# A change to a kernel

A Trainium2 kernel in Tile. Each change is traced through the code before it is run; then its result is given, and at the end why.

## The reference

~~~python
import numpy as np
import jax
import jax.numpy as jnp
def _softmax(x, axis=-1):
    return jax.nn.softmax(x, axis=axis)
def _gelu(x):
    return jax.nn.gelu(x, approximate=True)
def _silu(x):
    return jax.nn.silu(x)
def _sigmoid(x):
    return jax.nn.sigmoid(x)
def _layernorm(x, axis=-1, eps=1e-05):
    m = jnp.mean(x, axis=axis, keepdims=True)
    v = jnp.var(x, axis=axis, keepdims=True)
    return (x - m) / jnp.sqrt(v + eps)
def _scatter_add(tgt, idx, src, axis=0):
    return tgt.at[idx].add(src)
def _segment_sum(src, seg, n):
    return jax.ops.segment_sum(src, seg, n)
kernel_name = 'mk_xattn_seq_d1_seqx_r2_da25b8'
def setup_inputs(seed: int=0):
    np.random.seed(seed)
    _w = jnp.asarray
    def _rec_inputs():
        import jax
        import jax.numpy as jnp
        _rk = jax.random.key(seed)
        x = -0.0002928 + 1 * jax.random.normal(jax.random.fold_in(_rk, 1), (4, 2048, 512), jnp.float32)
        _lenS = 2048 - jax.random.randint(jax.random.fold_in(_rk, 7), (4,), 0, max(1, 2048 // 4) + 1, jnp.int32)
        _lenS2 = 77 - jax.random.randint(jax.random.fold_in(_rk, 8), (4,), 0, max(1, 77 // 4) + 1, jnp.int32)
        _ctx_1024P = jax.random.normal(jax.random.fold_in(_rk, 11), (4, 16, 512), jnp.float32)
        _ctx_1024c = jax.random.dirichlet(jax.random.fold_in(_rk, 511), 0.3 * jnp.ones((16,), jnp.float32), (4, 77))
        _ctx_1024t = jnp.einsum('bsk,bkd->bsd', _ctx_1024c, _ctx_1024P)
        _ctx_1024t = _ctx_1024t * jax.lax.rsqrt(jnp.mean(jnp.square(_ctx_1024t)) + 1e-12) * 0.953939
        ctx_1024 = -1.39393e-06 + 0.999914 * (_ctx_1024t + 0.3 * jax.random.normal(jax.random.fold_in(_rk, 611), (4, 77, 512), jnp.float32))
        _validS = jnp.arange(2048)[None, :] < _lenS[:, None]
        _validS2 = jnp.arange(77)[None, :] < _lenS2[:, None]
        _causal = jnp.tril(jnp.ones((2048, 2048), dtype=bool))
        mask_BxSxS2_bk1 = jnp.broadcast_to(_validS2[:, None, :], (4, 2048, 77))
        return (x, ctx_1024, mask_BxSxS2_bk1)
    x, ctx_1024, mask_BxSxS2_bk1 = _rec_inputs()
    def _L0_xattn_setup():
        import jax, jax.numpy as jnp
        import numpy as np
        B, S, D, H = (2, 1024, 512, 16)
        HD = D // H
        EPS = 1e-05
        key = jax.random.key(seed)
        ks = jax.random.split(key, 9)
        q = jax.random.normal(ks[0], (B, S, D), dtype=jnp.float32)
        k = jax.random.normal(ks[1], (B, S, D), dtype=jnp.float32)
        v = jax.random.normal(ks[2], (B, S, D), dtype=jnp.float32)
        sc = 1.0 / np.sqrt(D)
        wq = jax.random.normal(ks[3], (D, D), dtype=jnp.float32) * sc
        wk = jax.random.normal(ks[4], (D, D), dtype=jnp.float32) * sc
        wv = jax.random.normal(ks[5], (D, D), dtype=jnp.float32) * sc
        wo = jax.random.normal(ks[6], (D, D), dtype=jnp.float32) * sc
        gamma = jnp.ones((D,), dtype=jnp.float32)
        beta = jnp.zeros((D,), dtype=jnp.float32)
        causal = ~jnp.tril(jnp.ones((S, S), dtype=bool))
        mask = jnp.broadcast_to(causal, (B, S, S))
        return {'q': q, 'k': k, 'v': v, 'wq': wq, 'wk': wk, 'wv': wv, 'wo': wo, 'gamma': gamma, 'beta': beta, 'mask': mask}
    _L0_xattn_all = _L0_xattn_setup()
    _L0_xattn_in = {k: v for k, v in _L0_xattn_all.items() if k in ('wq', 'wk', 'wv', 'wo', 'gamma', 'beta')}
    del _L0_xattn_all
    return {'x': x, 'ctx_1024': ctx_1024, 'mask_BxSxS2_bk1': mask_BxSxS2_bk1, 'L0_xattn_wq': _L0_xattn_in['wq'], 'L0_xattn_wk': _L0_xattn_in['wk'], 'L0_xattn_wv': _L0_xattn_in['wv'], 'L0_xattn_wo': _L0_xattn_in['wo'], 'L0_xattn_gamma': _L0_xattn_in['gamma'], 'L0_xattn_beta': _L0_xattn_in['beta']}
def reference(x, ctx_1024, mask_BxSxS2_bk1, L0_xattn_wq, L0_xattn_wk, L0_xattn_wv, L0_xattn_wo, L0_xattn_gamma, L0_xattn_beta):
    import jax
    import jax.numpy as jnp
    def _L0_xattn_ref(q, k, v, wq, wk, wv, wo, gamma, beta, mask):
        import jax, jax.numpy as jnp
        import numpy as np
        B, S, D, H = (2, 1024, 512, 16)
        HD = D // H
        EPS = 1e-05
        Bq, Lq, _ = q.shape
        Lk = k.shape[1]
        qs = (q @ wq).reshape(Bq, Lq, H, HD).transpose(0, 2, 1, 3)
        ks_ = (k @ wk).reshape(Bq, Lk, H, HD).transpose(0, 2, 1, 3)
        vs = (v @ wv).reshape(Bq, Lk, H, HD).transpose(0, 2, 1, 3)
        scores = jnp.einsum('bhqd,bhkd->bhqk', qs, ks_) / jnp.sqrt(jnp.float32(HD))
        scores = jnp.where(mask[:, None, :, :], -jnp.inf, scores)
        attn_w = jax.nn.softmax(scores, axis=-1)
        attn = jnp.einsum('bhqk,bhkd->bhqd', attn_w, vs)
        attn = attn.transpose(0, 2, 1, 3).reshape(Bq, Lq, H * HD)
        out = attn @ wo + q
        mu = jnp.mean(out, axis=-1, keepdims=True)
        var = jnp.mean((out - mu) ** 2, axis=-1, keepdims=True)
        return (out - mu) / jnp.sqrt(var + EPS) * gamma + beta
    x = _L0_xattn_ref(x, ctx_1024, ctx_1024, L0_xattn_wq, L0_xattn_wk, L0_xattn_wv, L0_xattn_wo, L0_xattn_gamma, L0_xattn_beta, mask_BxSxS2_bk1)
    return x
_drawn_inputs = setup_inputs
def setup_inputs(seed=0):
    import zlib
    import numpy as np
    out = dict(_drawn_inputs(seed))
    spreads = {'L0_xattn_gamma': (1.0, 0.2), 'L0_xattn_beta': (0.0, 0.1)}
    factors = {}
    for name, (base, spread) in spreads.items():
        noise = np.random.default_rng([zlib.crc32(name.encode()), seed]).standard_normal(out[name].shape)
        drawn = base * np.exp(spread * noise) if base else spread * noise
        out[name] = jnp.asarray(drawn.astype(out[name].dtype))
    for name, factor in factors.items():
        out[name] = (out[name] * factor).astype(out[name].dtype)
    return out
~~~

## The kernel

This version passes the check below.

~~~python
import contextlib
from contextlib import ExitStack
import concourse.bass as bass
import concourse.tile as tile
from concourse import mybir
from concourse._compat import with_exitstack
F32 = mybir.dt.float32
F32R = mybir.dt.float32r
BF16 = mybir.dt.bfloat16
U8 = mybir.dt.uint8
AF = mybir.ActivationFunctionType
ALU = mybir.AluOpType
AX = mybir.AxisListType
PSUM = bass.MemoryType.PSUM
P = 128
D = 512
H = 16
HD = 32
NK = 77
TAIL_K = 19
NK2 = NK + TAIL_K
NP = H // 2
PW = 160
GH = 4
NG = H // GH
HEADS = [GH * g + j for j in range(GH) for g in range(NG)]
NC_D = D // P
BLK = 256
GRP = 2 * BLK
MASKED = -3.0e38
CEIL = 2.9e38
EPS = 1.0e-5
WARM = 8
NPB = 3
KSCALE = 1.0 / HD**0.5
LATE = 48
CUT = 27
JOIN = 6
HALVES = [slice(0, D // 2), slice(D // 2, D)]
PAIR = """
k-7 q4 S T1.30 D b-3.0 a-3.1 T0.1 b-3.1 T0.3 T1.11 i4 e0.1 T1.10 j4 T1.31 T0.2 O-6 g5 e1.11 O-5 L e0.3 f-7 T0.0 t-1
e0.2 T1.14 Q5 +-6 T1.3 +-5 x-4 e0.0 r0 B T1.1 e1.15 n0 Q6 x-3 s-6 e1.10 e1.1 w-7 e1.14 V-2 e1.3 s-5 q5 k-8 f-8 P-1
t0 w-8 r1 a-2.0 n1
"""
JOINT = """ a24.1 b24.0 b24.1 """
ORDER = """
S54 T54.3 i31 e54.3 T54.0 O49 q58 e54.0 k47 T54.2 T54.1 +49 t53 S55 T55.0 T55.1 Q59 f47 x50 x52 T55.3 e54.2 T55.2
e54.1 j31 r54 n54 O48 q59 s49 P26.9s +48 S56 e55.0 P26.4s e55.2 e55.1 e55.3 T56.1 T56.0 P26.6g P26.0s V25 T56.2 x51
r55 a25.0 a25.1 t54 e56.1 S57 e56.2 T56.3 T57.2 Q62 P26.2g P26.8s n55 e56.3 T57.1 Q60 t55 u49 b25.0 e56.0 P26.3g Q63
e57.1 p49 e57.2 T57.3 T57.0 r56 w47 s48 b25.1 P26.5s x59 e57.3 x53 S58 P26.10s P26.7g P27.7g q62 e57.0 k46 n56 q60
P27.0s q63 u48 p48 T58.1 T58.2 P26.1s P27.1s P26.11s T58.3 e58.1 r57 t56 P27.11s n57 Q61 P27.6s f46 e58.2 T58.0 V26
q61 a26.1 t57 a26.0 x55 f48 e58.0 S59 P27.2s T59.2 P27.5s e58.3 T59.3 e59.3 P27.3s P28.4g P27.8s T59.0 O51 b26.0
P28.11g T59.1 P27.9s +51 P28.6g r58 e59.2 P28.5g O50 P27.10s b26.1 s51 e59.1 P27.4s n58 S60 Y0 u51 +50 P28.0s x57
e59.0 P28.7g P28.10s V27 T60.0 T60.1 a27.0 T60.2 a27.1 T60.3 e60.1 r59 t58 w46 P28.3s P28.9s S61 n59 O52 P28.1s
e60.3 b27.0 s50 T61.0 T61.3 t59 f49 u50 e61.0 e61.3 T61.2 b27.1 T61.1 O53 P28.8s P29.1g P29.9g e61.2 O54 S62 +52
e61.1 +53 s52 x54 r61 P28.2s V28 +54 P29.7g e60.2 x62 T62.1 T62.2 O55 p50 n61 e60.0 T62.3 x56 P29.4s r60 n60 T62.0
t61 v51 M0 P29.8s a28.0 a28.1 b28.1 b28.0 f50 t60 +55 O57 e62.2 P29.6s e62.1 P29.5s P29.10s +57 P30.6g P29.3s
P29.11s k51 P29.2s P29.0s P30.10s P30.1s e62.0 e62.3 u52 v52 S63 V29 P30.2s T63.0 P30.9s P30.5g s53 P30.7g P30.11a
s55 T63.1 r62 a29.1 P30.4s T63.3 P30.0s e63.0 P30.3s n62 b29.1 T63.2 O56 a29.0 b29.0 e63.1 I54 u53 e63.3 P30.8s s57
h63.0 y55 t62 +56 f51 O59 u55 e63.2 x58 O58 x60 k52 m63.0 y54 V30 h63.1 m63.1 I56 U62.7s U62.6s +59 J56 a30.1 u56
U62.4s U62.8s R63.0 U62.9s x61 U62.11s s59 y57 a30.0 u57 +58 u59 b30.1 b30.0 U62.5s z57 R63.1 y53 J54 R63.3 U62.1s
U62.0a R63.2 w48 E63.0a f52 w51 s58 U62.10s O60 U62.3s +60 w50 O61 U62.2a w52 y58 X63 M1 z53 E63.1a v56 v59 s60 z55
+61 y60 E63.2a u54 W62 u58 k56 E63.3a w49 w57 u60 z54 k59 c62 w54 I61 J61 W63 f56 z58 c63 d62 y61 w53 z60 w55 u61
f59 O62 w56 d63 z61 +62 s62 y62 w58 w61 w59 O63 u62 s63 z62 w60 y63 u63 w62 z63 w63
"""
@with_exitstack
def xattn_layernorm(
    ctx: ExitStack,
    tc: tile.TileContext,
    x: bass.AP,
    xT: bass.AP,
    xT0: bass.AP,
    ctxT: bass.AP,
    mask: bass.AP,
    wq: bass.AP,
    wk: bass.AP,
    wv: bass.AP,
    wo: bass.AP,
    gamma: bass.AP,
    beta: bass.AP,
    out: bass.AP,
):
    nc = tc.nc
    NB = mask.shape[0]
    TPB = mask.shape[2]
    NT = NB * TPB
    NBLK = NT // 2
    ctx.enter_context(tc.manual_schedule())
    const = ctx.enter_context(tc.tile_pool(name="const", bufs=1))
    sb = ctx.enter_context(tc.tile_pool(name="sb", bufs=2))
    ps = ctx.enter_context(tc.tile_pool(name="ps", bufs=8, space=PSUM))
    ring, kept, rows, summed = [], set(), {}, set()
    held = {}
    def bank(name):
        while len(ring) % 8 in kept:
            ring.append(ring[-8])
        ring.append(ring[-8] if kept else ps.tile([P, 512], F32, tag="mm", name=name))
        return ring[-1]
    def keep(k):
        rows[k] = bank(f"row_{k}")
        kept.add((len(ring) - 1) % 8)
        nc.scalar.copy(rows[k], (gam, bet)[k])
    const.tile([P, 96], F32, name="pad")
    wqh = const.tile([P, NC_D, D], F32R, name="wqh")
    wql = const.tile([P, NC_D, D], F32R, name="wql")
    woh = const.tile([P, NC_D, D], F32R, name="woh")
    wol = const.tile([P, NC_D, D], F32R, name="wol")
    kct = const.tile([P, NG, NB, NK2], F32, name="kct")
    vsb = const.tile([NK2, NB, D], F32, name="vsb")
    gam = const.tile([P, D], F32, name="gam")
    bet = const.tile([P, D], F32, name="bet")
    small = const.tile([P, 128], F32, name="small")
    ident = const.tile([P, D // 2], F32, name="ident")
    warm = ident.bitcast(BF16)
    ident = ident[:, :P]
    unit = ident.bitcast(F32R)
    mhalf, mneg, gates, meps = small[:, 0:2], small[:, 2:4], small[:, 4:5], small[:, 5:7]
    mcol = small[:, None, 7:8]
    last_st = small[:, 8:20].rearrange("p (n s) -> p n s", n=2)
    pbuf = [const.tile([P, NP, PW], F32, name=f"pbuf{i}") for i in range(NPB)]
    vm = small[:NK2, 64:128].rearrange("p (a r) -> p a r", a=2)
    stage_a = sb.tile([P, 2, NC_D, D], F32, tag="PT", name="stage_a")
    stage_b = sb.tile([P, 2, NC_D, D], F32, tag="PT", name="stage_b")
    ctx_f = sb.tile([P, NC_D, NB, NK2], F32, tag="B0", bufs=1, name="ctx_f")
    ctx_h = sb.tile([P, NC_D, NB, P], F32R, tag="B1", bufs=1, name="ctx_h")
    wvh = [sb.tile([P, D], F32R, tag="o", bufs=8, name=f"wvh{c}") for c in range(NC_D)]
    wv2 = [sb.tile([P, 2, D], F32R, tag=t, name=f"wvl{t}") for t in ("AH", "AL")]
    wvl = [wv2[c // 2][:, c % 2] for c in range(NC_D)]
    ctx_2 = [sb.tile([P, 2, NB, P], F32R, tag=t, name=f"ctx_l{t}") for t in ("AH", "AL")]
    ctx_s = [[ctx_h[:, c], ctx_2[c // 2][:, c % 2]] for c in range(NC_D)]
    def wview(w, c):
        return w[c * P : (c + 1) * P, :]
    def split(hi, lo, src):
        nc.scalar.copy(hi, src)
        nc.vector.tensor_tensor(lo, src, hi.bitcast(F32), ALU.subtract)
    def slot(h):
        g, j = divmod(h, GH)
        return 2 * (NG * (j // 2) + g) + j % 2
    def keys_of(h):
        return slice(TAIL_K, NK2) if h % 2 == 0 else slice(0, NK)
    fx, gx, qd, qp, bat, pts = {}, {}, {}, {}, {}, {}
    scs, nmax, sums, bts, at, pas = {}, {}, {}, {}, {}, {}
    od, pos, mvs, rns, vd, ris, ends, flips = {}, {}, {}, {}, {}, {}, {}, {}
    def load_xT(g, c):
        fx[g, c] = sb.tile([P, 2, GRP], F32, tag="xtf", name=f"xtf_{g}_{c}")
        nc.sync.dma_start(fx[g, c], xT[g, :, c : c + 2])
    def cast_xT(g, c):
        if g not in gx:
            gx[g] = [sb.tile([P, NC_D, GRP], F32R, tag=t, name=f"{t}_{g}") for t in ("xth", "xtl")]
        nc.scalar.copy(gx[g][0][:, c : c + 2], fx[g, c])
    def split_xT(g, c):
        h, l = (a[:, c : c + 2] for a in gx[g])
        nc.gpsimd.tensor_tensor(l, fx.pop((g, c)), h.bitcast(F32), ALU.subtract)
    def q_rows(pq, m, g, rs):
        h, l = gx[g]
        n = 0
        for c in range(NC_D):
            for w, r in ((wqh, h), (wqh, l), (wql, h)):
                wc = w[:, c, m * P : (m + 1) * P]
                if n == 6 and m % 2 and g > JOIN // 4 + 1:
                    for cols in HALVES:
                        nc.tensor.matmul(pq[:, cols], wc, r[:, c, cols], start=False, stop=False)
                else:
                    nc.tensor.matmul(pq, wc, r[:, c, rs], start=(n == 0), stop=(n == 11))
                n += 1
    def q_visit(g, m):
        if g not in qd:
            qd[g] = sb.tile([P, NG, GRP], F32, tag="q", name=f"q_{g}")
        pq = qp[g, m] = bank(f"pq_{g}_{m}")
        if g:
            q_rows(pq, m, g, slice(0, GRP))
        else:
            for i in range(2):
                q_rows(pq[:, i * BLK : (i + 1) * BLK], m + i, 0, slice(BLK, GRP))
    def q_evac(g, m):
        pq = qp.pop((g, m))
        if g:
            nc.vector.tensor_copy(qd[g][:, m, :], pq)
        else:
            nc.vector.tensor_copy(qd[0][:, m : m + 2, BLK:], pq.rearrange("p (m r) -> p m r", m=2))
    def keys_part(pks, m, cs):
        for c in cs:
            n = 0
            for w, i in ((woh, 0), (woh, 1), (wol, 0)):
                nc.tensor.matmul(
                    pks[m][:, : NB * (NK + 1)],
                    w[:, c, m * P : (m + 1) * P],
                    ctx_s[c][i][:, :, : NK + 1],
                    start=(c == 0 and n == 0),
                    stop=(c == NC_D - 1 and n == 2),
                )
                n += 1
    def keys_evac(pks, m):
        for i, eng in ((m, nc.scalar), (m + 1, nc.vector)):
            pk = pks[i][:, : NB * (NK + 1)].rearrange("p (b k) -> p b k", b=NB)[:, :, :NK]
            for dst, src in ((kct[:, i, :, TAIL_K:], pk), (kct[:, i, :, :TAIL_K], pk[:, :, NK - TAIL_K :])):
                if eng is nc.scalar:
                    eng.activation(dst, src, AF.Copy, scale=KSCALE)
                else:
                    eng.tensor_scalar(dst, src, KSCALE, None, ALU.mult)
    def value_rows():
        vi = sb.tile([NK2, 2, 32], F32, tag="o", bufs=8, name="vi")
        for q0 in range(0, NK2, 32):
            for a, (z0, z1) in enumerate(((NK, NK2), (NK - TAIL_K, NK))):
                nc.vector.memset(vi[q0 : q0 + 32, a], 1.0)
                lo, hi = max(z0, q0), min(z1, q0 + 32)
                if lo < hi:
                    nc.vector.memset(vi[q0 : q0 + 32, a, lo - q0 : hi - q0], 0.0)
        nc.vector.transpose(vm, vi)
    def deal_last():
        for a in (ctx_h, *ctx_2):
            dealt = a[:, :, NB - 1, :NK2].rearrange("p c (r k) -> p c r k", k=32)
            nc.scalar.copy(a[:, :, : NB - 1, NK2:], dealt.bitcast(F32))
    def values(r):
        pv = bank(f"pv_{r}")
        n = 0
        for c in range(NC_D):
            for i, v in ((0, wvh), (0, wvl), (1, wvh)):
                nc.tensor.matmul(pv, ctx_s[c][i][:, r, :], v[c], start=(n == 0), stop=(n == 11))
                n += 1
        vd[r] = pv
    def values_evac(r):
        pv = vd.pop(r)
        for b, p0, k0, n in ((r, 0, 0, NK2), (NB - 1, NK2, 32 * r, 32)):
            src, dst = (a.rearrange("p (q a d) -> p q a d", a=2, d=HD) for a in (pv[p0 : p0 + n], vsb[k0 : k0 + n, b]))
            rows_of = vm[k0 : k0 + n, :, 0][:, None, :, None].to_broadcast((n, NP, 2, HD))
            nc.vector.tensor_tensor(dst, src, rows_of, ALU.mult)
    def load_wv():
        for c in range(NC_D):
            nc.sync.dma_start(stage_b[:, 0, c], wview(wv, c))
            nc.gpsimd.dma_start(wvh[c], wview(wv, c))
    def gate(src):
        nc.gpsimd.tensor_copy(gates, src)
    def split_wv():
        for c in range(NC_D):
            nc.vector.tensor_tensor(wvl[c], stage_b[:, 0, c], wvh[c].bitcast(F32), ALU.subtract)
    def load_wo():
        for c in range(NC_D):
            nc.sync.dma_start(stage_b[:, 1, c], wview(wo, c))
        nc.gpsimd.dma_start(woh, wo.rearrange("(c p) e -> p c e", p=P))
        nc.sync.dma_start(gam, gamma.to_broadcast((P, D)))
        nc.sync.dma_start(bet, beta.to_broadcast((P, D)))
    def split_wo(c):
        nc.gpsimd.tensor_tensor(wol[:, c], stage_b[:, 1, c], woh[:, c].bitcast(F32), ALU.subtract)
    def load_mask(b):
        m8 = sb.tile([P, TPB, NK2], U8, tag="m8", bufs=1, name=f"m8_{b}")
        nc.sync.dma_start(m8, mask[b])
        mb = sb.tile([P, TPB, NK2], BF16, tag="mb", name=f"mb_{b}")
        bat[b] = (mb, m8)
    def mask_bias(b, ts=slice(0, TPB)):
        mb, m8 = bat[b]
        nc.vector.tensor_scalar(mb[:, ts], m8[:, ts], MASKED, None, ALU.mult)
    def mask_quarter(b, i):
        mb, m8 = bat[b]
        ts = slice(i * TPB // 4, (i + 1) * TPB // 4)
        nc.vector.tensor_tensor(mb[:, ts], m8[:, ts], mcol.to_broadcast((P, TPB // 4, NK2)), ALU.mult)
    def scores(t):
        nmax[t] = sb.tile([P, H], F32, tag="nm", bufs=3, name=f"nm_{t}")
        sums[t] = sb.tile([P, H], F32, tag="sum", bufs=3, name=f"sum_{t}")
        sc = [bank(f"sc_{t}_{j}") for j in range(GH)]
        scs[t] = {(g, j): sc[j][:, g * NK : (g + 1) * NK] for g in range(NG) for j in range(GH)}
        for g in range(NG):
            for half in range(0, P, P // 2):
                for j in range(GH):
                    score(t, g, j, half, P // 2)
    def score(t, g, j, r0, n):
        q = slice(HD * j, HD * (j + 1))
        at = (t % 4) * P + r0
        nc.tensor.matmul(
            scs[t][g, j][r0 : r0 + n],
            qd[t // 4][q, g, at : at + n],
            kct[q, g, t // TPB, keys_of(j)],
            start=True,
            stop=True,
        )
    def scores_pair(b):
        for t in (2 * b, 2 * b + 1):
            nmax[t] = sb.tile([P, H], F32, tag="nm", bufs=3, name=f"nm_{t}")
            sums[t] = sb.tile([P, H], F32, tag="sum", bufs=3, name=f"sum_{t}")
            scs[t] = {}
        own = [bank(f"sc_{b}_{j}") for j in range(GH)]
        both = [bank(f"sc_{b}_{j}") for j in ("e", "f")]
        units = []
        for j in range(GH):
            mine = [(2 * b, g) for g in range(NG)] + [(2 * b + 1, g) for g in range(NG)]
            for i, (t, g) in enumerate(mine):
                bk, at = (own[j], i) if i < 6 else (both[j // 2], 2 * (j % 2) + i - 6)
                scs[t][g, j] = bk[:, at * NK : (at + 1) * NK]
            units.append(mine[6:] + mine[:6] if j % 2 == 0 else mine)
        for i in range(6):
            for half in range(0, P, P // 2):
                for j in range(GH):
                    score(*units[j][i], j, half, P // 2)
        held[b] = units
    def scores_rest(b):
        units = held.pop(b)
        for i in (6, 7):
            for js in ((0, 2), (3, 1)):
                for half in range(0, P, P // 2):
                    for j in js:
                        score(*units[j][i], j, half, P // 2)
    def maxima(t, lo, hi):
        pb = pbuf[t % NPB]
        mb = bat[t // TPB][0]
        nm = nmax[t]
        for h in HEADS[lo:hi]:
            g, j = divmod(h, GH)
            i = slot(h)
            nc.vector.tensor_tensor_reduce(
                pb[:, i // 2, (i % 2) * NK : (i % 2 + 1) * NK],
                scs[t][g, j],
                mb[:, t % TPB, keys_of(h)],
                -1.0,
                CEIL,
                ALU.add,
                ALU.min,
                accum_out=nm[:, i : i + 1],
            )
    def exps(t, lo, hi):
        pb = pbuf[t % NPB]
        for i in map(slot, HEADS[lo:hi]):
            p = pb[:, i // 2, (i % 2) * NK : (i % 2 + 1) * NK]
            nc.scalar.activation(
                p, p, AF.Exp, bias=nmax[t][:, i : i + 1], scale=-1.0, accum_out=sums[t][:, i : i + 1]
            )
    def recip(t):
        ris[t] = sb.tile([P, H], F32, tag="ri", bufs=3, name=f"ri_{t}")
        nc.vector.reciprocal(ris[t], sums[t])
    def normalise(t):
        pv = pbuf[t % NPB][:, :, : 2 * NK].rearrange("p q (a k) -> p q a k", a=2)
        rv = ris[t].rearrange("p (q a) -> p q a", a=2)[:, :, :, None]
        nc.gpsimd.tensor_tensor(pv, pv, rv.to_broadcast((P, NP, 2, NK)), ALU.mult)
    def half_view(ap, r):
        return ap[:, r * H // 2 : (r + 1) * H // 2]
    def recip_half(t, r):
        if t not in ris:
            ris[t] = sb.tile([P, H], F32, tag="ri", bufs=3, name=f"ri_{t}")
        nc.vector.reciprocal(half_view(ris[t], r), half_view(sums[t], r))
    def normalise_half(t, r):
        pv = pbuf[t % NPB][:, r * NG : (r + 1) * NG, : 2 * NK].rearrange("p q (a k) -> p q a k", a=2)
        rv = half_view(ris[t], r).rearrange("p (q a) -> p q a", a=2)[:, :, :, None]
        nc.gpsimd.tensor_tensor(pv, pv, rv.to_broadcast((P, NG, 2, NK)), ALU.mult)
    def transp(t):
        b, tt = divmod(t, 2)
        if b not in bts:
            bts[b] = sb.tile([P, 5, 2 * NP * 32], F32, tag=f"B{b % 2}", bufs=1, name=f"B_{b}")
        if b < NBLK - 1:
            bt = bts[b].rearrange("p c (q t r) -> p c q t r", q=NP, t=2)[:, :, :, tt, :]
        else:
            bt = bts[b].rearrange("p c (t q r) -> p c q t r", q=NP, t=2)[:, :, :, tt, :]
        nc.vector.transpose(
            bt.rearrange("p c q r -> p q c r"),
            pbuf[t % NPB].rearrange("p q (c r) -> p q c r", c=5),
        )
    def regroup_part(b, n, queue, cols=slice(0, 2 * NP * 32)):
        if b not in pts:
            pts[b] = sb.tile([P, 4, 2, 2 * NP * 32], F32, tag="PT", name=f"PT_{b}")
        c, i = divmod(n, 4)
        bt = bts[b][32 * i : 32 * i + 32, :, cols]
        src = bt[:, 2:3].to_broadcast((32, 2, cols.stop - cols.start)) if c == 2 else bt[:, c : c + 4 : 3]
        queue.dma_start(pts[b][32 * c : 32 * c + 32, i, :, cols], src)
    def regroup(b):
        for n in range(12):
            regroup_part(b, n, nc.sync)
    def regroup_tile(t, n, queue):
        tt = t % 2
        regroup_part(t // 2, n, queue, slice(tt * NP * 32, (tt + 1) * NP * 32))
    def flip(t, i):
        pr = flips[t, i] = bank(f"pr_{t}_{i}")
        for k in range(GH):
            q, a = divmod(GH * i + k, 2)
            nc.tensor.transpose(pr[:NK, k * P : (k + 1) * P], pbuf[t % NPB][:, q, a * NK : (a + 1) * NK], ident)
    def flipped(t):
        b, tt = divmod(t, 2)
        if b not in pts:
            pts[b] = sb.tile([P, 4, 2, 2 * NP * 32], F32, tag="PT", name=f"PT_{b}")
        return pts[b].rearrange("p i a (t x r) -> p (i a) t x r", t=2, r=P)[:NK, :, tt]
    def flip_evac(t, i, copy):
        rows_of = flips[t, i][:NK].rearrange("p (q a r) -> p q a r", q=2, a=2)
        copy(flipped(t)[:, 2 * i : 2 * i + 2], rows_of)
    def av(b):
        pt = pts[b].rearrange("p i a (q t r) -> p i a q t r", q=NP, t=2)
        for i in range(2):
            pas[b, i] = bank(f"pa_{b}_{i}")
        for g in range(NG):
            for j in range(GH):
                h = g * GH + j
                nc.tensor.matmul(
                    pas[b, g // 2][HD * j : HD * (j + 1), (g % 2) * BLK : (g % 2 + 1) * BLK],
                    vsb[:, 2 * b // TPB, HD * h : HD * (h + 1)],
                    pt[:NK2, :, h % 2, slot(h) // 2].rearrange("p i t r -> p t i r"),
                    start=True,
                    stop=True,
                )
    def av_flipped(t):
        b, tt = divmod(t, 2)
        pas[b, tt] = bank(f"pa_{b}_{tt}")
        turned = spare(NG - 1)[:NK]
        for g in range(NG):
            for j in range(GH):
                h = g * GH + j
                nc.tensor.matmul(
                    pas[b, tt][HD * j : HD * (j + 1), g * P : (g + 1) * P],
                    (turned if h % 2 else vsb[:NK, NB - 1])[:, HD * h : HD * (h + 1)],
                    flipped(t)[:, slot(h) // 2, slot(h) % 2],
                    start=True,
                    stop=True,
                )
    def av_tile(t):
        if (t, 0) in flips:
            av_flipped(t)
            return
        b, tt = divmod(t, 2)
        pt = pts[b].rearrange("p i a (t q r) -> p i a t q r", q=NP, t=2)
        pas[b, tt] = bank(f"pa_{b}_{tt}")
        for g in range(NG):
            for j in range(GH):
                h = g * GH + j
                nc.tensor.matmul(
                    pas[b, tt][HD * j : HD * (j + 1), g * P : (g + 1) * P],
                    vsb[:, t // TPB, HD * h : HD * (h + 1)],
                    pt[:NK2, :, h % 2, tt, slot(h) // 2],
                    start=True,
                    stop=True,
                )
    def at_part(b, k, i, by_tile):
        if by_tile:
            return at[b][k][:, :, i * P : (i + 1) * P], pas[b, i].rearrange("p (m r) -> p m r", m=NG)
        return at[b][k][:, 2 * i : 2 * i + 2], pas[b, i].rearrange("p (m r) -> p m r", m=2)
    def av_hi(b, i, by_tile=False):
        if b not in at:
            at[b] = [sb.tile([P, NG, BLK], F32R, tag=t, name=f"{t}_{b}") for t in ("AH", "AL")]
        nc.scalar.copy(*at_part(b, 0, i, by_tile))
    def av_lo(b, i, by_tile=False):
        hv, pv = at_part(b, 0, i, by_tile)
        nc.vector.tensor_tensor(at_part(b, 1, i, by_tile)[0], pv, hv.bitcast(F32), ALU.subtract)
    def place(t):
        if t < NT - 8:
            od[t] = sb.tile([P, D], F32, tag="o", bufs=8, name=f"o_{t}")
        elif t < NT - 4:
            if 0 not in ends:
                ends[0] = sb.tile([P, NC_D, GRP], F32R, tag="xth", name="o_end").bitcast(F32)
            od[t] = ends[0][:, t % 4]
        else:
            if t // 2 not in ends:
                ends[t // 2] = sb.tile([P, 2, GRP], F32, tag="xtf", name=f"o_end_{t}")
            od[t] = ends[t // 2][:, t % 2]
    def load_x(t):
        place(t)
        nc.sync.dma_start(od[t], x[t * P : (t + 1) * P, :])
    def resid(t):
        pos[t] = bank(f"po_{t}")
        if t < NT - 4:
            nc.tensor.matmul(pos[t], ident, od[t], start=True, stop=False)
            return
        place(t)
        for c in range(NC_D):
            for n, part in enumerate(gx[t // 4]):
                rows_t = part[:, c, t % 4 * P : (t % 4 + 1) * P]
                nc.tensor.matmul(pos[t][:, c * P : (c + 1) * P], rows_t, unit, start=(c == 0 and n == 0), stop=False)
    def o_proj(t):
        b, tt = divmod(t, 2)
        rs = slice(tt * P, tt * P + P)
        ah, al = at[b]
        first = t not in pos
        if first:
            pos[t] = bank(f"po_{t}")
        prods = [(n == 2, c, a, w) for c in range(NC_D) for n, (a, w) in enumerate(((ah, woh), (ah, wol), (al, woh)))]
        if t >= 2 * CUT:
            prods.sort(key=lambda p: p[0])
        halves = [slice(0, D)] if t < NT - 1 else HALVES
        for cols in halves:
            for n, (_, c, a, w) in enumerate(prods):
                go = first and n == 0 and cols.start == 0
                done = n == 11 and cols.stop == D
                nc.tensor.matmul(pos[t][:, cols], a[:, c, rs], w[:, c, cols], start=go, stop=done)
    def residual(t):
        nc.vector.tensor_tensor(od[t], pos.pop(t), od[t], ALU.add)
    def moments(t):
        b, tt = divmod(t, 2)
        st = sb.tile([P, 6], F32, tag="st", bufs=3, name=f"st_{t}")
        nc.vector.bn_stats(st, od[t])
        if tt == 0:
            mvs[b] = sb.tile([P, 2, 2], F32, tag="mv", bufs=3, name=f"mv_{b}")
            rns[b] = sb.tile([P, 2, 2], F32, tag="rn", bufs=3, name=f"rn_{b}")
        mv, rn = mvs[b], rns[b]
        nc.vector.bn_aggr(mv[:, tt, :], st)
        if tt == 1:
            nc.gpsimd.tensor_tensor(rn[:, 0, :], mv[:, :, 1], meps, ALU.add)
            nc.gpsimd.tensor_tensor(rn[:, 0, :], rn[:, 0, :], mhalf, ALU.pow)
            nc.gpsimd.tensor_tensor(rn[:, 1, :], mv[:, :, 0], rn[:, 0, :], ALU.mult)
            nc.gpsimd.tensor_tensor(rn[:, 1, :], rn[:, 1, :], mneg, ALU.mult)
    def scale(t):
        o = od[t]
        tt = t % 2
        rn = rns[t // 2]
        nc.scalar.activation(o, o, AF.Identity, bias=rn[:, 1, tt : tt + 1], scale=rn[:, 0, tt : tt + 1])
    def affine(t):
        o = od[t]
        nc.gpsimd.tensor_tensor(o, o, gam, ALU.mult)
        nc.gpsimd.tensor_tensor(o, o, bet, ALU.add)
    def store(t):
        nc.sync.dma_start(out[t * P : (t + 1) * P, :], od.pop(t))
    def moments_one(t):
        if t < NT - 1:
            st = sb.tile([P, 6], F32, tag="st", bufs=3, name=f"st_{t}")
            nc.vector.bn_stats(st, pos.get(t, od[t]))
        else:
            st = last_st
            for n, cols in enumerate(HALVES):
                nc.vector.bn_stats(st[:, n], pos.get(t, od[t])[:, cols])
        mvs[t, 1] = sb.tile([P, 4], F32, tag="mvt", bufs=64 - LATE, name=f"mvt_{t}")
        nc.vector.bn_aggr(mvs[t, 1][:, :2], st)
    def spare(i):
        if "spare" not in ends:
            ends["spare"] = sb.tile([P, NG, GRP], F32, tag="q", name="spare")
        return ends["spare"][:, i]
    def turn_values():
        v = spare(NG - 1)
        nc.sync.dma_start(v[:TAIL_K], vsb[NK:, NB - 1])
        nc.sync.dma_start(v[TAIL_K:NK], vsb[: NK - TAIL_K, NB - 1])
    def act_mean(t):
        mvs[t, 1] = sb.tile([P, 4], F32, tag="mvt", bufs=64 - LATE, name=f"mvt_{t}")
        nc.scalar.activation(
            spare(t % (NG - 1)), pos.get(t, od[t]), AF.Identity, scale=1.0 / D, accum_out=mvs[t, 1][:, 0:1]
        )
    def act_squares(t):
        mv = mvs[t, 1]
        nc.scalar.activation(
            spare(t % (NG - 1)), pos.get(t, od[t]), AF.Square, bias=mv[:, 0:1], scale=-1.0, accum_out=mv[:, 1:2]
        )
        summed.add(t)
    def rsqrt_one(t):
        mv = mvs[t, 1]
        if t in summed:
            nc.gpsimd.tensor_scalar(mv[:, 2:3], mv[:, 1:2], 1.0 / D, meps[:, :1], ALU.mult, ALU.add)
        else:
            nc.gpsimd.tensor_tensor(mv[:, 2:3], mv[:, 1:2], meps[:, :1], ALU.add)
        nc.gpsimd.tensor_tensor(mv[:, 2:3], mv[:, 2:3], mhalf[:, :1], ALU.pow)
    def bias_one(t):
        mv = mvs[t, 1]
        nc.gpsimd.tensor_tensor(mv[:, 3:4], mv[:, 0:1], mv[:, 2:3], ALU.mult)
        nc.gpsimd.tensor_tensor(mv[:, 3:4], mv[:, 3:4], mneg[:, :1], ALU.mult)
    def scale_one(t):
        mv = mvs[t, 1]
        nc.scalar.activation(od[t], pos.pop(t, od[t]), AF.Identity, bias=mv[:, 3:4], scale=mv[:, 2:3])
    def pool_scale(t):
        mv = mvs[t, 1]
        nc.gpsimd.tensor_scalar(od[t], od[t], mv[:, 0:1], mv[:, 2:3], ALU.subtract, ALU.mult)
    def stretch(t):
        nc.scalar.activation(od[t], od[t], AF.Identity, scale=mvs[t, 1][:, 2:3])
    def shift(t):
        nc.gpsimd.tensor_tensor(od[t], od[t], bet, ALU.add)
    def centre(t):
        row = gam if t in pos else rows.get(0, gam)
        nc.vector.scalar_tensor_tensor(od[t], pos.pop(t, od[t]), mvs[t, 1][:, 0:1], row, ALU.subtract, ALU.mult)
    def finish_last(t):
        for cols, queue in zip(HALVES, (nc.sync, nc.scalar)):
            o = od[t][:, cols]
            nc.vector.scalar_tensor_tensor(o, o, mvs[t, 1][:, 2:3], rows.get(1, bet)[:, cols], ALU.mult, ALU.add)
            queue.dma_start(out[t * P : (t + 1) * P, cols], o)
    def finish(t):
        nc.vector.scalar_tensor_tensor(od[t], od[t], mvs[t, 1][:, 2:3], rows.get(1, bet), ALU.mult, ALU.add)
    nc.gpsimd.memset(ident[:, : P // 2], 0.0)
    nc.gpsimd.memset(mhalf, -0.5)
    nc.gpsimd.memset(mneg, -1.0)
    nc.gpsimd.memset(meps, EPS)
    nc.gpsimd.memset(mcol, MASKED)
    for pb in pbuf:
        nc.gpsimd.memset(pb[:, :, 2 * NK :], 0.0)
    pw = bank("pw")
    for i in range(WARM):
        nc.tensor.matmul(pw, warm[:, :P], warm[:, None, :P].to_broadcast((P, 4, P)), start=True, stop=True)
    for i in range(18):
        nc.tensor.matmul(pw[:, :32], warm[:, :P], warm[:, :32], start=True, stop=True)
    for c in range(0, NC_D, 2):
        fx[0, c] = sb.tile([P, 2, GRP], F32, tag="xtf", name=f"xtf_0_{c}")
    gx[0] = [sb.tile([P, NC_D, GRP], F32R, tag=t, name=f"{t}_0") for t in ("xth", "xtl")]
    qd[0] = sb.tile([P, NG, GRP], F32, tag="q", name="q_0")
    x0h, x0l = (a[:, :, :BLK] for a in gx[0])
    f0 = {c: fx[0, c].rearrange("p c r -> p (c r)").rearrange("p (h c r) -> p h c r", h=2, c=2) for c in (0, 2)}
    for c in range(0, NC_D, 2):
        nc.sync.dma_start(f0[c][:, 0], xT0[0, :, c : c + 2])
        (nc.sync if c else nc.scalar).dma_start(stage_a[:, 0, c], wview(wq, c))
        nc.sync.dma_start(stage_a[:, 0, c + 1], wview(wq, c + 1))
    for c in range(NC_D):
        if c % 2 == 0:
            nc.sync.dma_start(ctx_f[:, c : c + 2], ctxT[:, c : c + 2])
        nc.sync.dma_start(stage_a[:, 1, c], wview(wk, c))
    load_mask(0)
    for c in range(0, NC_D, 2):
        nc.sync.dma_start(f0[c][:, 1], xT0[1, :, c : c + 2])
    value_rows()
    pq0 = [bank(f"pq_0_{m}") for m in range(NG)]
    for c in range(NC_D):
        if c == 0:
            nc.vector.tensor_copy(wqh[:, 0], stage_a[:, 0, 0])
        split(x0h[:, c], x0l[:, c], f0[c // 2 * 2][:, 0, c % 2])
        if c == 0:
            nc.vector.tensor_tensor(wql[:, 0], stage_a[:, 0, 0], wqh[:, 0].bitcast(F32), ALU.subtract)
        else:
            split(wqh[:, c], wql[:, c], stage_a[:, 0, c])
        for n, (w, r) in enumerate(((wqh, x0h), (wqh, x0l), (wql, x0h))):
            for m in range(NG):
                nc.tensor.matmul(
                    pq0[m][:, :BLK],
                    w[:, c, m * P : (m + 1) * P],
                    r[:, c, :],
                    start=(c == 0 and n == 0),
                    stop=(c == NC_D - 1 and n == 2),
                )
    for c in range(NC_D):
        split(ctx_s[c][0][:, :, :NK2], ctx_s[c][1][:, :, :NK2], ctx_f[:, c])
        split(woh[:, c], wol[:, c], stage_a[:, 1, c])
    for m in range(0, NG, 2):
        nc.scalar.copy(qd[0][:, m, :BLK], pq0[m][:, :BLK])
        nc.vector.tensor_copy(qd[0][:, m + 1, :BLK], pq0[m + 1][:, :BLK])
    pks = [bank(f"pk_{m}") for m in range(NG)]
    for c in range(NC_D):
        for m in range(NG):
            keys_part(pks, m, (c,))
    for c in range(0, NC_D, 2):
        split(*(a[:, c : c + 2, BLK:] for a in gx[0]), f0[c][:, 1])
    deal_last()
    q_visit(0, 0)
    mask_bias(0, slice(0, TPB // 2))
    gate(stage_a[:, 1, NC_D - 1, D - 1 :])
    load_wv()
    for m in range(0, NG, 2):
        keys_evac(pks, m)
    for c in range(0, NC_D, 2):
        fx[1, c] = stage_a[:, 0, c : c + 2]
        nc.sync.dma_start(fx[1, c], xT[1, :, c : c + 2])
    for c in range(0, NC_D, 2):
        load_xT(2, c)
    NGRP = NT // 4
    early = {0: [(0, 2)], 1: [(1, 0), (1, 1)], 2: [(1, 2), (1, 3)], 3: [], 4: [(2, 0), (2, 1)]}
    casts = {0: [(1, 0), (1, 2)], 2: [(2, 0), (2, 2)]}
    def visits(u):
        return early[u] if u in early else [divmod(u + 5, 4)] * (u + 5 < 4 * NGRP)
    def pieces(u):
        return casts.get(u) or [((u + 8) // 4, u % 4)] * (u + 8 < 4 * NGRP)
    evac = [(0, 0)]
    for u in range(0, JOIN, 2):
        n = u // 2
        m, k = divmod(u, TPB)
        for q in pieces(u + 2):
            if u >= 4:
                load_xT(*q)
        for t in (u - 4, u - 3):
            if t >= 0:
                load_x(t)
        scores(u)
        maxima(u, 0, H // 2)
        if u == 2:
            recip(1)
            normalise(1)
            split_wo(0)
            split_wo(1)
        for q in evac:
            q_evac(*q)
        maxima(u, H // 2, H)
        for q in pieces(u):
            cast_xT(*q)
        exps(u, 0, H)
        for q in pieces(u):
            split_xT(*q)
        if u == 0:
            mask_bias(0, slice(TPB // 2, TPB))
        if u >= 6:
            o_proj(u - 6)
        for v in {2: (0,)}.get(u, ()):
            values(v)
        for q in visits(u):
            q_visit(*q)
        if u >= 6:
            residual(u - 6)
            moments(u - 6)
        if u == 2:
            load_xT(*pieces(4)[0])
        if u == 2:
            transp(0)
        if u:
            transp(u - 1)
            regroup(n - 1)
        if u == 2:
            values_evac(0)
        if u == 4:
            values_evac(2)
        if u >= 8:
            scale(u - 8)
            scale(u - 7)
        if u >= 8:
            affine(u - 8)
        if u != 2:
            for q in visits(u):
                q_evac(*q)
        if u == 0:
            load_wo()
            nc.gpsimd.memset(ident, 0.0)
            nc.gpsimd.affine_select(unit, unit, [[-1, P]], ALU.not_equal, 1.0, base=0, channel_multiplier=1)
        if k == TPB - 6 and m + 1 < NB:
            load_mask(m + 1)
        if k == TPB - 4 and m + 1 < NB:
            mask_bias(m + 1)
        if u:
            recip(u)
        if u >= 4:
            av(n - 2)
            av_hi(n - 2, 0)
            av_hi(n - 2, 1)
        scores(u + 1)
        maxima(u + 1, 0, H // 4)
        if u >= 4:
            av_lo(n - 2, 0)
        maxima(u + 1, H // 4, H // 2)
        if u >= 4:
            av_lo(n - 2, 1)
        maxima(u + 1, H // 2, H)
        if u == 0:
            split_wv()
            recip(0)
        if u == 2:
            for q in visits(u):
                q_evac(*q)
        normalise(u)
        for c in {2: (2, 3)}.get(u, ()):
            split_wo(c)
        if u >= 8:
            affine(u - 7)
        exps(u + 1, 0, H // 4)
        exps(u + 1, H // 4, H)
        if u >= 5:
            o_proj(u - 5)
        if u >= 5:
            residual(u - 5)
        if u >= 4:
            transp(u)
        if u == 2:
            values(1)
            values_evac(1)
            values(2)
        evac = visits(u + 1)
        for q in evac:
            q_visit(*q)
        if u >= 5:
            moments(u - 5)
        if u:
            recip(u + 1)
            normalise(u + 1)
        if u == 2:
            transp(2)
        if u >= 8:
            store(u - 8)
            store(u - 7)
    tile_ops = {
        "S": scores, "r": recip, "n": normalise, "t": transp, "W": av_tile, "x": load_x, "X": resid, "O": o_proj,
        "+": residual, "u": rsqrt_one, "y": centre, "z": finish, "k": scale, "f": affine, "w": store,
        "v": bias_one, "K": stretch, "G": shift, "p": pool_scale, "I": act_mean, "J": act_squares, "M": keep,
    }
    tile_parts = {"T": maxima, "e": exps}
    visits = {"Q": q_visit, "q": q_evac}
    inputs = {"g": load_xT, "i": cast_xT, "j": split_xT}
    q4, by = H // 4, {"s": nc.sync, "a": nc.scalar, "g": nc.gpsimd}
    def do(op, k, part=0, queue="s"):
        if op == "k" and k >= LATE:
            scale_one(k)
        elif op == "z" and k == NT - 1:
            finish_last(k)
        elif op == "w" and k == NT - 1:
            od.pop(k)
        elif op in tile_ops:
            tile_ops[op](k)
        elif op in tile_parts:
            lo, size = (q4 * part, q4) if part < 10 else (2 * part - 20, 2) if part < 20 else (part - 20, 1)
            tile_parts[op](k, lo, lo + size)
        elif op == "s":
            (moments_one if k >= LATE else moments)(k)
        elif op in "hm":
            (recip_half if op == "h" else normalise_half)(k, part)
        elif op in visits:
            visits[op](*divmod(k, 4))
        elif op in inputs:
            inputs[op](k // 2, k % 2 * 2)
        elif op == "P":
            regroup_part(k, part, by[queue])
        elif op == "U":
            regroup_tile(k, part, by[queue])
        elif op == "R":
            flip(k, part)
        elif op == "E":
            flip_evac(k, part, nc.vector.tensor_copy if queue == "v" else nc.scalar.copy)
        elif op == "Y":
            turn_values()
        elif op == "V":
            av(k)
        elif op in "ab":
            (av_hi if op == "a" else av_lo)(k, part)
        else:
            (av_hi if op == "c" else av_lo)(k // 2, k % 2, True)
    def read(word):
        op, (k, part) = word[0], (word[1:] + ".").split(".")[:2]
        queue = part[-1:] if part[-1:].isalpha() else ""
        return op, int(k or 0), int(part[: len(part) - len(queue)] or 0), queue or "s"
    def pair(n):
        u = 2 * n
        words = PAIR.split()
        if n == JOIN // 2:
            words.remove("O-6")
            words.insert(words.index("D"), "O-6")
        for word in words:
            op, k, part, queue = read(word)
            if op == "S":
                scores_pair(n)
            elif op == "D":
                scores_rest(n)
            elif op in "LB":
                m, at = divmod(u, TPB)
                if m + 1 < NB and op == "L" and at == TPB - 10:
                    load_mask(m + 1)
                elif m + 1 < NB and op == "B" and at >= TPB - 8:
                    mask_quarter(m + 1, (at - TPB + 8) // 2)
            elif op == "P" and "." not in word:
                regroup(n + k)
            elif op in "Qq":
                if op == "Q" or divmod(2 * n + k, 4) in qp:
                    do(op, 2 * n + k)
            elif op in "gij":
                do(op, n + k)
            elif op in "PVab":
                if op in "PV" or n + k > JOIN // 2 - 3:
                    do(op, n + k, part, queue)
            elif u + k >= 0:
                do(op, u + k, part, queue)
    for n in range(JOIN // 2, CUT):
        pair(n)
    for word in (JOINT + ORDER).split():
        do(*read(word))
def kernel(
    x,
    ctx_1024,
    mask_BxSxS2_bk1,
    L0_xattn_wq,
    L0_xattn_wk,
    L0_xattn_wv,
    L0_xattn_wo,
    L0_xattn_gamma,
    L0_xattn_beta,
):
    import numpy as np
    import concourse.bacc as bacc
    from concourse.bass_utils import run_bass_kernel_spmd
    x = np.asarray(x)
    c = np.asarray(ctx_1024)
    mk = np.asarray(mask_BxSxS2_bk1)
    B, S, Dm = x.shape
    N = B * S
    xf = np.ascontiguousarray(x.reshape(N, Dm))
    arrays = {
        "x": xf,
        "xT": np.ascontiguousarray(xf.reshape(N // GRP, GRP, Dm // P, P).transpose(0, 3, 2, 1)),
        "xT0": np.ascontiguousarray(xf[:GRP].reshape(2, BLK, Dm // P, P).transpose(0, 3, 2, 1)),
        "ctxT": np.ascontiguousarray(
            np.concatenate([c, c[:, NK - TAIL_K :]], 1).reshape(B, NK2, Dm // P, P).transpose(3, 2, 0, 1)
        ),
        "mask": np.ascontiguousarray(
            np.concatenate([mk[..., NK - TAIL_K :], mk], -1).reshape(B, S // P, P, NK2).transpose(0, 2, 1, 3)
        ),
        "wq": np.ascontiguousarray(L0_xattn_wq),
        "wk": np.ascontiguousarray(L0_xattn_wk),
        "wv": np.ascontiguousarray(L0_xattn_wv),
        "wo": np.ascontiguousarray(L0_xattn_wo),
        "gamma": np.ascontiguousarray(L0_xattn_gamma).reshape(1, Dm),
        "beta": np.ascontiguousarray(L0_xattn_beta).reshape(1, Dm),
    }
    nc = bacc.Bacc("TRN2", target_bir_lowering=False, num_devices=1, dynamic_dma_scratch_size=8192)
    args = [
        nc.dram_tensor(n, a.shape, mybir.dt.from_np(a.dtype), kind="ExternalInput").ap() for n, a in arrays.items()
    ]
    o = nc.dram_tensor("out", (N, Dm), F32, kind="ExternalOutput").ap()
    with tile.TileContext(nc, schedule_with_timeline_sim=True) as tc:
        xattn_layernorm(tc, *args, o)
    r = run_bass_kernel_spmd(nc, [arrays], core_ids=[0])
    return r.results[0]["out"].reshape(B, S, Dm)
~~~

## The check

Each version is built for the chip and then run in the instruction-level simulator with its race detector on. The run must end, and the outputs must be finite and agree with the reference within bounds. A version can fail by a data race, a semaphore race, a deadlock, NaN or inf, wrong values, a read of memory that it has not written, or a refusal by the build. The simulator fills memory that was never written with NaN and refuses most reads of bytes that still belong to an earlier tile. Tile gives a tile its slot at its first write; tiles of one tag take their slots in the order in which the code first writes them, while other ready work may be reordered; a deadlock over slots is found when the kernel is built.

## Change 1, to the kernel above

~~~diff
--- before.py
+++ after.py
@@ -44,24 +44,25 @@
 """
 JOINT = """ a24.1 b24.0 b24.1 """
 ORDER = """
-S54 T54.3 i31 e54.3 T54.0 O49 q58 e54.0 k47 T54.2 T54.1 +49 t53 S55 T55.0 T55.1 Q59 f47 x50 x52 T55.3 e54.2 T55.2
-e54.1 j31 r54 n54 O48 q59 s49 P26.9s +48 S56 e55.0 P26.4s e55.2 e55.1 e55.3 T56.1 T56.0 P26.6g P26.0s V25 T56.2 x51
-r55 a25.0 a25.1 t54 e56.1 S57 e56.2 T56.3 T57.2 Q62 P26.2g P26.8s n55 e56.3 T57.1 Q60 t55 u49 b25.0 e56.0 P26.3g Q63
-e57.1 p49 e57.2 T57.3 T57.0 r56 w47 s48 b25.1 P26.5s x59 e57.3 x53 S58 P26.10s P26.7g P27.7g q62 e57.0 k46 n56 q60
-P27.0s q63 u48 p48 T58.1 T58.2 P26.1s P27.1s P26.11s T58.3 e58.1 r57 t56 P27.11s n57 Q61 P27.6s f46 e58.2 T58.0 V26
-q61 a26.1 t57 a26.0 x55 f48 e58.0 S59 P27.2s T59.2 P27.5s e58.3 T59.3 e59.3 P27.3s P28.4g P27.8s T59.0 O51 b26.0
-P28.11g T59.1 P27.9s +51 P28.6g r58 e59.2 P28.5g O50 P27.10s b26.1 s51 e59.1 P27.4s n58 S60 Y0 u51 +50 P28.0s x57
-e59.0 P28.7g P28.10s V27 T60.0 T60.1 a27.0 T60.2 a27.1 T60.3 e60.1 r59 t58 w46 P28.3s P28.9s S61 n59 O52 P28.1s
-e60.3 b27.0 s50 T61.0 T61.3 t59 f49 u50 e61.0 e61.3 T61.2 b27.1 T61.1 O53 P28.8s P29.1g P29.9g e61.2 O54 S62 +52
-e61.1 +53 s52 x54 r61 P28.2s V28 +54 P29.7g e60.2 x62 T62.1 T62.2 O55 p50 n61 e60.0 T62.3 x56 P29.4s r60 n60 T62.0
-t61 v51 M0 P29.8s a28.0 a28.1 b28.1 b28.0 f50 t60 +55 O57 e62.2 P29.6s e62.1 P29.5s P29.10s +57 P30.6g P29.3s
-P29.11s k51 P29.2s P29.0s P30.10s P30.1s e62.0 e62.3 u52 v52 S63 V29 P30.2s T63.0 P30.9s P30.5g s53 P30.7g P30.11a
-s55 T63.1 r62 a29.1 P30.4s T63.3 P30.0s e63.0 P30.3s n62 b29.1 T63.2 O56 a29.0 b29.0 e63.1 I54 u53 e63.3 P30.8s s57
-h63.0 y55 t62 +56 f51 O59 u55 e63.2 x58 O58 x60 k52 m63.0 y54 V30 h63.1 m63.1 I56 U62.7s U62.6s +59 J56 a30.1 u56
-U62.4s U62.8s R63.0 U62.9s x61 U62.11s s59 y57 a30.0 u57 +58 u59 b30.1 b30.0 U62.5s z57 R63.1 y53 J54 R63.3 U62.1s
-U62.0a R63.2 w48 E63.0a f52 w51 s58 U62.10s O60 U62.3s +60 w50 O61 U62.2a w52 y58 X63 M1 z53 E63.1a v56 v59 s60 z55
-+61 y60 E63.2a u54 W62 u58 k56 E63.3a w49 w57 u60 z54 k59 c62 w54 I61 J61 W63 f56 z58 c63 d62 y61 w53 z60 w55 u61
-f59 O62 w56 d63 z61 +62 s62 y62 w58 w61 w59 O63 u62 s63 z62 w60 y63 u63 w62 z63 w63
+A27 T55.30 D27 T54.3 i31 e54.3 T54.0 O49 q58 e54.0 k47 T54.2 T54.1 +49 t53 T55.11 T55.10 T55.1 Q59 f47 x50 x52 T55.3
+e54.2 T55.31 T55.14 e54.1 j31 r54 n54 O48 q59 s49 P26.9s +48 A28 T57.30 D28 e55.0 P26.4s e55.2 e55.1 e55.3 T56.1 T56.0
+P26.6g P26.0s V25 T56.2 x51 r55 a25.0 a25.1 t54 e56.1 e56.2 T56.3 T57.31 T57.14 Q62 P26.2g P26.8s n55 e56.3 T57.1 Q60
+t55 u49 b25.0 e56.0 P26.3g Q63 e57.1 p49 e57.2 T57.3 T57.11 T57.10 r56 w47 s48 b25.1 P26.5s x59 e57.3 x53 A29 T59.30
+D29 P26.10s P26.7g P27.7g q62 e57.0 k46 n56 q60 P27.0s q63 u48 p48 T58.1 T58.2 P26.1s P27.1s P26.11s T58.3 e58.1 r57
+t56 P27.11s n57 Q61 P27.6s f46 e58.2 T58.0 V26 q61 a26.1 t57 a26.0 x55 f48 e58.0 P27.2s T59.31 T59.14 P27.5s e58.3
+T59.3 e59.3 P27.3s P28.4g P27.8s T59.11 T59.10 O51 b26.0 P28.11g T59.1 P27.9s +51 P28.6g r58 e59.2 P28.5g O50 P27.10s
+b26.1 s51 e59.1 P27.4s n58 A30 T61.30 D30 Y0 u51 +50 P28.0s x57 e59.0 P28.7g P28.10s V27 T60.0 T60.1 a27.0 T60.2 a27.1
+T60.3 e60.1 r59 t58 w46 P28.3s P28.9s n59 O52 P28.1s e60.3 b27.0 s50 T61.11 T61.10 T61.3 t59 f49 u50 e61.0 e61.3
+T61.31 T61.14 b27.1 T61.1 O53 P28.8s P29.1g P29.9g e61.2 O54 S62 +52 e61.1 +53 s52 x54 r61 P28.2s V28 +54 P29.7g e60.2
+x62 T62.1 T62.2 O55 p50 n61 e60.0 T62.3 x56 P29.4s r60 n60 T62.0 t61 v51 M0 P29.8s a28.0 a28.1 b28.1 b28.0 f50 t60 +55
+O57 e62.2 P29.6s e62.1 P29.5s P29.10s +57 P30.6g P29.3s P29.11s k51 P29.2s P29.0s P30.10s P30.1s e62.0 e62.3 u52 v52
+S63 V29 P30.2s T63.0 P30.9s P30.5g s53 P30.7g P30.11a s55 T63.1 r62 a29.1 P30.4s T63.3 P30.0s e63.0 P30.3s n62 b29.1
+T63.2 O56 a29.0 b29.0 e63.1 I54 u53 e63.3 P30.8s s57 h63.0 y55 t62 +56 f51 O59 u55 e63.2 x58 O58 x60 k52 m63.0 y54 V30
+h63.1 m63.1 I56 U62.7s U62.6s +59 J56 a30.1 u56 U62.4s U62.8s R63.0 U62.9s x61 U62.11s s59 y57 a30.0 u57 +58 u59 b30.1
+b30.0 U62.5s z57 R63.1 y53 J54 R63.3 U62.1s U62.0a R63.2 w48 E63.0a f52 w51 s58 U62.10s O60 U62.3s +60 w50 O61 U62.2a
+w52 y58 X63 M1 z53 E63.1a v56 v59 s60 z55 +61 y60 E63.2a u54 W62 u58 k56 E63.3a w49 w57 u60 z54 k59 c62 w54 I61 J61
+W63 f56 z58 c63 d62 y61 w53 z60 w55 u61 f59 O62 w56 d63 z61 +62 s62 y62 w58 w61 w59 O63 u62 s63 z62 w60 y63 u63 w62
+z63 w63
 """
 @with_exitstack
 def xattn_layernorm(
@@ -757,6 +758,7 @@
         "S": scores, "r": recip, "n": normalise, "t": transp, "W": av_tile, "x": load_x, "X": resid, "O": o_proj,
         "+": residual, "u": rsqrt_one, "y": centre, "z": finish, "k": scale, "f": affine, "w": store,
         "v": bias_one, "K": stretch, "G": shift, "p": pool_scale, "I": act_mean, "J": act_squares, "M": keep,
+        "A": scores_pair, "D": scores_rest,
     }
     tile_parts = {"T": maxima, "e": exps}
     visits = {"Q": q_visit, "q": q_evac}
~~~

### Trace

1. The diff, hunk by hunk.
 - `ORDER`: S54 to S61 become `A27`, `A28`, `A29`, `A30`, each followed by `T55.30 D27`, `T57.30 D28`, `T59.30 D29`, `T61.30 D30`. Quarter words for odd tiles are cut into smaller pieces. Touched: PSUM tag `mm`, `nm`/`sum` (bufs=3), and `pbuf[t % 3]`.
 - `tile_ops`: gains `"A": scores_pair` and `"D": scores_rest`, called with b = 27 to 30.

2. Do the new words reach the right functions? `read("A27")` gives op A, k=27, and `do` calls `scores_pair(27)`, covering tiles 54 and 55. `T55.30` has part 30, so lo = 10, size 1: `HEADS[10:11]`. HEADS is j-major, so entry 10 is j=2, g=2, head 10. All names exist. This closes.

3. Do the pieces cover every head once? For 55: 30→[10], 11→[2,3], 10→[0,1], 1→[4..7], 3→[12..15], 31→[11], 14→[8,9]; that is 0 to 15. Tiles 57, 59 and 61 use the same seven words. Each `e` comes after its columns: `e55.0` after T55.11 and T55.10, `e57.2` after T57.31 and T57.14, `e59.1` after T59.1, `e61.2` after T61.14. This closes.

4. Is the score data written before each max? For b=27, even j takes `mine[6:] + mine[:6]`, so its first two units are (55,2) and (55,3) in `both[j // 2]`. Thus (55, g=2, j=2) is written by `scores_pair` and T55.30 reads it validly before D27. Units 6 and 7, written by `scores_rest`, are (55,0),(55,1) for j 0 and 2, and (55,2),(55,3) for j 1 and 3; all their maxima come after D. All groups are `start=True, stop=True`, so accumulation bits carry nothing over. This closes.

5. Is there a PSUM slot deadlock? Each A takes 6 banks of 8.
 - A28: q59 and +48 are emitted already, so the two banks V25 takes make 8. Q62 waits for maxima that depend on nothing after it.
 - A29: Q62, Q60 and Q63 are still unevacuated, so 6 + 3 = 9. First writes go `both[0]`, `own[1]`, `both[1]`, `own[3]`, `own[0]`, `own[2]`. Five banks are free; `own[2]` waits for q62. T59.30 needs only `both[1]`, filled before that point, so VectorE passes T59.30 and reaches q62.
 - V26: the six, Q61 and `pa_26_0` make 8; `pa_26_1` can take Q61's bank, freed by q61, which stands before T59.31 on VectorE.
 - A30: O50 plus six is 7; +50 precedes V27. O52 then waits for b27.0 or a finished score bank, neither depending on O52.
 No cycle follows from the printed lines with slots taken from free ones.

6. The `nm` tag with 3 slots: first writes run 55, 54, 57, 56, 59, 58, 61, 60. nm_56 can need nm_55's slot, and e55.0 to e55.3 stand before T56.1. nm_58 against nm_57: e57.0 stands before T58.1. nm_60 against nm_59: e59.0 stands before T60.0. The `sum` tag is first written in `e` words, with r of the tile three back emitted already. This closes.

7. The later `M0` and `ring[-8]` logic: after A30 the bank calls are V27 (2), O52, O53, O54, S62 (4), V28 (2), O55, then `row_0`. The last eight handles are newer than A30, so the changed call count only shifts the index modulo 8 consistently. This closes.

8. Does an early maximum overwrite a `pbuf` still in use? `maxima` writes `pb = pbuf[t % NPB]` with NPB = 3, so tile t reuses tile t−3's buffer, whose last reader is `transp(t - 3)`.
 - T55.30: 55 % 3 = 1, previous tile 52. `t0` of `pair(26)` is transp(52), emitted before ORDER. Closes.
 - T57.30: 57 % 3 = 0, previous tile 54. The new text reads `r54 n54 O48 q59 s49 P26.9s +48 A28 T57.30 D28 ... r55 a25.0 a25.1 t54`. t54 stands after T57.30. The old text had its first T57 word, T57.2, after t54.
 - In `PAIR`, `T1.30` meets tile u−2, transposed by `t0` of the previous pair. That arrangement does not hold here.

9. What does T57.30 overwrite? Head 10: `slot(10)` = 2·(4·1 + 2) + 0 = 12, so `pbuf[0][:, 6, 0:77]`, holding tile 54's normalised probabilities for head 10. `transp(54)` reads all of `pbuf[0]`. Tile's dependencies follow code order, so T57.30 runs after n54 and t54 after T57.30. No race arises; the transpose deterministically takes tile 57's raw values.

10. What are those values? The `tensor_tensor_reduce` stores (score + mask bias) · −1.0; CEIL caps only the minimum. With `MASKED = -3.0e38`, masked keys hold about +3.0e38 and valid keys hold minus the score. `av_tile` is not used for block 27; `av(27)` multiplies this by `vsb`. Values are of order 1, and 3.0e38 · v exceeds the fp32 limit of 3.4e38 when |v| is above about 1.13, over 32 columns and every masked key. Infinities of both signs follow, and `av_lo` subtracts inf from inf. The NaN spreads through `o_proj` over tile 54's rows.

11. Does the input hold masked keys in that batch? Tiles 54 and 57 lie in batch 3 (48 to 63). Its length is 77 minus a draw from 0 to 19, so only a draw of 0 leaves finite numbers.

12. The other pairs: T59.30 writes `pbuf[2]` before n56 and t56; T61.30 writes `pbuf[1]` before n58 and t58. n56 also scales tile 59's stored scores by tile 56's reciprocals. The same fault occurs three times.

13. Weighing: the overwrite is certain on every schedule, being fixed by code order. Bank and slot counts show no earlier stop. Overflow to inf and NaN is the expected first symptom; finite wrong values would follow only if batch 3 had no masked key. The forecast is NaN or inf.

Verdict before the run: it produces NaN or inf (chance of passing: 3 in 100).

### Result

The version produced NaN or inf.

~~~text
NonfiniteError: pa_27_1_8343 has 3712 nonfinite elements, 5.6640625%
~~~

## Why change 1 failed

Another version passed the same check. Against the failing version:

~~~diff
--- before.py
+++ after.py
@@ -44,15 +44,15 @@
 """
 JOINT = """ a24.1 b24.0 b24.1 """
 ORDER = """
-A27 T55.30 D27 T54.3 i31 e54.3 T54.0 O49 q58 e54.0 k47 T54.2 T54.1 +49 t53 T55.11 T55.10 T55.1 Q59 f47 x50 x52 T55.3
-e54.2 T55.31 T55.14 e54.1 j31 r54 n54 O48 q59 s49 P26.9s +48 A28 T57.30 D28 e55.0 P26.4s e55.2 e55.1 e55.3 T56.1 T56.0
-P26.6g P26.0s V25 T56.2 x51 r55 a25.0 a25.1 t54 e56.1 e56.2 T56.3 T57.31 T57.14 Q62 P26.2g P26.8s n55 e56.3 T57.1 Q60
-t55 u49 b25.0 e56.0 P26.3g Q63 e57.1 p49 e57.2 T57.3 T57.11 T57.10 r56 w47 s48 b25.1 P26.5s x59 e57.3 x53 A29 T59.30
-D29 P26.10s P26.7g P27.7g q62 e57.0 k46 n56 q60 P27.0s q63 u48 p48 T58.1 T58.2 P26.1s P27.1s P26.11s T58.3 e58.1 r57
-t56 P27.11s n57 Q61 P27.6s f46 e58.2 T58.0 V26 q61 a26.1 t57 a26.0 x55 f48 e58.0 P27.2s T59.31 T59.14 P27.5s e58.3
+i31 O49 q58 k47 +49 t53 A27 T55.30 D27 T54.3 e54.3 T54.0 e54.0 T54.2 T54.1 T55.11 T55.10 T55.1 Q59 f47 x50 x52 T55.3
+e54.2 T55.31 T55.14 e54.1 j31 r54 n54 O48 q59 s49 P26.9s +48 e55.0 P26.4s e55.2 e55.1 e55.3 P26.6g P26.0s V25 x51 r55
+a25.0 a25.1 t54 A28 T57.30 D28 T56.1 T56.0 T56.2 e56.1 e56.2 T56.3 T57.31 T57.14 Q62 P26.2g P26.8s n55 e56.3 T57.1 Q60
+t55 u49 b25.0 e56.0 P26.3g Q63 e57.1 p49 e57.2 T57.3 T57.11 T57.10 r56 w47 s48 b25.1 P26.5s x59 e57.3 x53 P26.10s
+P26.7g P27.7g q62 e57.0 k46 n56 q60 P27.0s q63 u48 p48 P26.1s P27.1s P26.11s r57 t56 P27.11s n57 Q61 P27.6s f46 V26
+q61 a26.1 t57 a26.0 x55 f48 A29 T59.30 D29 T58.1 T58.2 T58.3 e58.1 e58.2 T58.0 e58.0 P27.2s T59.31 T59.14 P27.5s e58.3
 T59.3 e59.3 P27.3s P28.4g P27.8s T59.11 T59.10 O51 b26.0 P28.11g T59.1 P27.9s +51 P28.6g r58 e59.2 P28.5g O50 P27.10s
-b26.1 s51 e59.1 P27.4s n58 A30 T61.30 D30 Y0 u51 +50 P28.0s x57 e59.0 P28.7g P28.10s V27 T60.0 T60.1 a27.0 T60.2 a27.1
-T60.3 e60.1 r59 t58 w46 P28.3s P28.9s n59 O52 P28.1s e60.3 b27.0 s50 T61.11 T61.10 T61.3 t59 f49 u50 e61.0 e61.3
+b26.1 s51 e59.1 P27.4s n58 Y0 u51 +50 P28.0s x57 e59.0 P28.7g P28.10s V27 a27.0 a27.1 r59 t58 w46 P28.3s P28.9s A30
+T61.30 D30 T60.0 T60.1 T60.2 T60.3 e60.1 n59 O52 P28.1s e60.3 b27.0 s50 T61.11 T61.10 T61.3 t59 f49 u50 e61.0 e61.3
 T61.31 T61.14 b27.1 T61.1 O53 P28.8s P29.1g P29.9g e61.2 O54 S62 +52 e61.1 +53 s52 x54 r61 P28.2s V28 +54 P29.7g e60.2
 x62 T62.1 T62.2 O55 p50 n61 e60.0 T62.3 x56 P29.4s r60 n60 T62.0 t61 v51 M0 P29.8s a28.0 a28.1 b28.1 b28.0 f50 t60 +55
 O57 e62.2 P29.6s e62.1 P29.5s P29.10s +57 P30.6g P29.3s P29.11s k51 P29.2s P29.0s P30.10s P30.1s e62.0 e62.3 u52 v52
~~~

`maxima` writes its result into `pbuf[t % NPB]` with NPB = 3, so tile 57 shares `pbuf[0]` with tile 54. The failing ORDER puts `A28 T57.30 D28` before `t54`. T57.30 is `HEADS[10:11]`, head 10, slot 12: it overwrites `pbuf[0][:, 6, 0:77]` after `n54` and before `transp(54)` reads it. Tile orders accesses as the code writes them, so every schedule transposes tile 57's raw negated scores, about +3.0e38 at masked keys. `av(27)` multiplies them by `vsb` and overflows.

Head 10 has g = 2, j = 2, which lands in `pas[27, 1]`, the tile named in the message. Tile 54's share there is 32 × 128 = 4096 elements, and 3712 = 29 × 128, so likely 29 of its 32 columns overflowed in all 128 rows.

The repair emits `t54 A28 T57.30`, puts A29 after `t56` and A30 after `t58`. The `mm` bank calls stay the same but come in another order (V25 now before A28, O49 before A27), and the overwrite is gone: a cure. The rule comes from the code: tile t's first maximum must follow `transp(t - 3)`. The passing kernel kept it, with `T57.2` after `t54`. A chip would be harmed too, because the emitted order itself destroys the data (not run).

The trace in hindsight. The forecast was right. Steps 8 to 10 decided it: the `pbuf` reuse, slot 12 and the overflow.

Step 12 is false where "T61.30 writes `pbuf[1]` before n58 and t58": the text reads `n58 A30 T61.30 D30`, so only `t58` comes later. The further overwrites by T59.30 and T61.30 are real, and the passing version has neither.

Step 11 is false in "only a draw of 0 leaves finite numbers", and the exception in step 13, a batch 3 with no masked key, cannot arise. The reference uses `jnp.where(mask, -jnp.inf, scores)` with a mask true for valid keys, so 77 minus the draw keys are masked, 58 to 77 of them; a draw of 0 masks all.

Step 7 is inexact in that the changed call count "shifts the index modulo 8": 32 bank calls become 24, so the index modulo 8 stays as it was; its conclusion holds.

The result settles step 5's deadlock doubt: the build finished.

To carry over. When a schedule string moves a tile's first maximum earlier, check for each rotating buffer, here `pbuf[t % 3]`, that the last reader of tile t − 3, its transpose, is still emitted before it; Tile keeps the code's order even when that order overwrites live data.
